# A change to a kernel

A Trainium2 kernel in Tile. Each change is traced through the code before it is run; then its result is given, and at the end why.

## The inputs

From the reference program:

~~~python
kernel_name = 'mk_conv_attn_hybrid_d2_conv_nchw128_5bd47a'
~~~

The reference program's inputs, by name, type and shape:

~~~text
x: float32 [16, 128, 64, 64]
L0_conv_W_in: float32 [128, 512]
L0_conv_conv_w: float32 [256, 4]
L0_conv_conv_b: float32 [256]
L0_conv_W_xproj: float32 [256, 40]
L0_conv_W_dt: float32 [8, 256]
L0_conv_b_dt: float32 [256]
L0_conv_A_log: float32 [256, 16]
L0_conv_D_param: float32 [256]
L0_conv_W_out: float32 [256, 128]
L1_attn_W_kv: float32 [2048, 128]
L1_attn_q_proj: float32 [8, 128]
L1_ffn_gate_w: float32 [64, 128]
L1_ffn_gate_b: float32 [64]
L1_ffn_weight1: float32 [64, 129, 512]
L1_ffn_weight2: float32 [64, 513, 128]
~~~

## The kernel

This version passes the check below. Parts that the changes do not touch are left out, as marked.

~~~python
from contextlib import ExitStack
import concourse.bass as bass
import concourse.tile as tile
from concourse import mybir
from concourse.masks import make_identity
from concourse._compat import with_exitstack
F32 = mybir.dt.float32
BF16 = mybir.dt.bfloat16
AF = mybir.ActivationFunctionType
ALU = mybir.AluOpType
PSUM = bass.MemoryType.PSUM
DRAM = bass.MemoryType.DRAM
P = 128
L = 512
NEG = -3.0e38
# ... lines 16 to 23 left out
def bc(ap, shape):
    return ap.to_broadcast(list(shape))
@with_exitstack
def conv_attn_hybrid(ctx: ExitStack, tc: tile.TileContext, x, w_in, conv_w, conv_b, w_xproj, w_dt, b_dt,
                     a_log, d_param, w_out, w_kv, q_proj, gate_w, gate_b, weight1, weight2, out):
    nc = tc.nc
    NB, C, HH, WW = x.shape
    T = HH * WW
    NBLK = T // L
    CB = L // P
    NCH = T // P
    DI = w_in.shape[1] // 2
    NH2 = DI // P
    R, N = w_dt.shape[0], a_log.shape[1]
    NX = R + 2 * N
    KC = conv_w.shape[1]
    HD = q_proj.shape[0]
    E = gate_w.shape[0]
# ... lines 42 to 45 left out
    assert C == P and O == P and NH2 == 2 and T % L == 0 and 2 * E == P and NB % 2 == 0 and NB <= 32
    x_f = x.rearrange("b c h w -> b c (h w)")
    out_f = out.rearrange("b c h w -> b c (h w)")
    dram = ctx.enter_context(tc.tile_pool(name="dram", bufs=1, space=DRAM))
# ... lines 50 to 52 left out
    o_d = dram.tile([NB, E, O], F32, name="o_d")
    const = ctx.enter_context(tc.tile_pool(name="const", bufs=1))
    ident = const.tile([P, P], F32, name="ident")
    make_identity(nc, ident)
    ones = const.tile([P, P], F32, name="ones")
    nc.gpsimd.memset(ones, 1.0)
    mean_w = const.tile([P, P], F32, name="mean_w")
    nc.gpsimd.memset(mean_w, 1.0 / C)
    eps = const.tile([P, 1], F32, name="eps")
    nc.gpsimd.memset(eps, 1e-5)
# ... lines 63 to 69 stand in the diff
        cmat = wp.tile([P, P], F32, name="cmat")
        nc.vector.tensor_tensor(cmat, ident, mean_w, ALU.subtract)
        identb = [wp.tile([P, P], BF16, name=f"identb{u}") for u in range(2)]
        nc.vector.tensor_copy(identb[0], ident)
        for u in range(2):
            nc.vector.tensor_copy(identb[1][:, bass.ts(u, 64)], ident[:, bass.ts(1 - u, 64)])
        minusb = wp.tile([P, P], BF16, name="minusb")
        nc.vector.tensor_scalar(minusb, ident, -1.0, None, ALU.mult)
        ident_hd = wp.tile([P, P], F32, name="ident_hd")
        nc.vector.tensor_scalar(ident_hd, ident, float(HD), None, ALU.mult)
# ... lines 80 to 89 left out
        wx = wp.tile([P, NH2, NX], F32, name="wx")
        wdt = wp.tile([R, DI], F32, name="wdt")
        wo = wp.tile([P, NH2, C], F32, name="wo")
        a_neg = wp.tile([P, NH2, N], F32, name="a_neg")
        cb = wp.tile([P, NH2], F32, name="cb")
        bdt = wp.tile([P, NH2], F32, name="bdt")
        dpar = wp.tile([P, NH2], F32, name="dpar")
        wk = wp.tile([P, HD, P], F32, name="wk")
        wv = wp.tile([P, HD, P], F32, name="wv")
        q1 = wp.tile([P, 4, 2, CB, 32], F32, name="q1")
        e1 = wp.tile([P, CB * 4, 2, 32], F32, name="e1")
        lh = wp.tile([P, L], BF16, name="lh")
        rh = wp.tile([P, 4, L], BF16, name="rh")
# ... lines 103 to 108 stand in the diff
        nc.vector.memset(negc, NEG)
        nc.vector.memset(q1, 0.0)
        nc.vector.memset(e1, 0.0)
        nc.vector.memset(carry, 0.0)
        nc.vector.memset(lh, 0.0)
        for u in range(2):
            rows = slice(64 * u, 64 * u + 64)
            nc.vector.tensor_reduce(negc[rows, :], ident[rows, 64 * u + 12 : 64 * u + 15], mybir.AxisListType.X, ALU.add)
        nc.vector.tensor_scalar(lh, lh, negc, None, ALU.subtract)
        nc.vector.memset(rh, 0.0)
        for x in range(4):
            for u in range(2):
                rows = slice(64 * u, 64 * u + 64)
                nc.vector.tensor_reduce(negc[rows, :], ident[rows, 64 * u + 3 * x : 64 * u + 3 * x + 3],
                                        mybir.AxisListType.X, ALU.add)
            nc.vector.tensor_scalar(rh[:, x, :], rh[:, x, :], negc, None, ALU.subtract)
        for c in range(CB):
            nc.vector.tensor_reduce(negc, ident.rearrange("p (j r) -> p r j", r=32)[:, c : c + 6 : 5, :],
                                    mybir.AxisListType.XY, ALU.add)
            nc.vector.tensor_scalar(off[:, c : c + 1], negc, 1.0, -OFF, ALU.subtract, ALU.mult)
        nc.vector.memset(negc, NEG)
        nc.sync.dma_start(wz, w_in[:, DI:])
        nc.sync.dma_start(wx, w_xproj.rearrange("(a p) j -> p a j", p=P))
        nc.sync.dma_start(wdt, w_dt)
        nc.sync.dma_start(wo, w_out.rearrange("(a p) j -> p a j", p=P))
        nc.sync.dma_start(a_neg, a_log.rearrange("(a p) n -> p a n", p=P))
        with nc.allow_non_contiguous_dma(reason="three small vectors"):
            nc.sync.dma_start(cb, conv_b.rearrange("(a p) -> p a", p=P))
            nc.sync.dma_start(bdt, b_dt.rearrange("(a p) -> p a", p=P))
            nc.sync.dma_start(dpar, d_param.rearrange("(a p) -> p a", p=P))
        nc.scalar.activation(a_neg, a_neg, AF.Exp)
        nc.vector.tensor_scalar(a_neg, a_neg, -1.0, None, ALU.mult)
        with tc.tile_pool(name="prep", bufs=1) as prep:
# ... lines 142 to 146 left out
            mask_ps = ps.tile([P, L], F32, tag="ps", name="mask_ps")
# ... lines 148 to 153 left out
            for k in range(KC):
                nc.vector.tensor_tensor(wc[:, k, :], wxs, cw[:, :, k], ALU.mult)
            qn = prep.tile([HD, P], F32, name="qn")
            nc.sync.dma_start(qn, q_proj)
            qt_ps = ps.tile([P, L], F32, tag="ps", name="qt_ps")
            nc.tensor.transpose(qt_ps[:, :HD], qn, ident[:HD, :HD])
            for g in range(2):
                for c in range(CB):
                    nc.vector.tensor_copy(q1[:, :, g, c, 5 * g + c], qt_ps[:, 4 * g : 4 * g + 4])
            kvn = prep.tile([P, HD, 2, C], F32, name="kvn")
            nc.sync.dma_start(kvn, w_kv.rearrange("(h d two) c -> d h two c", h=HD, two=2))
            for j, dst in ((0, wk), (1, wv)):
                for g in range(HD // 4):
                    tp = ps.tile([P, 4, P], F32, tag="ps", name="kvt_ps")
                    for h in range(4):
                        nc.tensor.transpose(tp[:, h, :], kvn[:, 4 * g + h, j, :], ident)
                    nc.vector.tensor_copy(dst[:, bass.ts(g, 4), :], tp)
        xp = st.enter_context(tc.tile_pool(name="xp", bufs=1))
        xsp = st.enter_context(tc.tile_pool(name="xsp", bufs=2))
# ... lines 173 to 179 stand in the diff
        vp_ = st.enter_context(tc.tile_pool(name="vp", bufs=2))
        a1 = st.enter_context(tc.tile_pool(name="a1", bufs=1))
        stp = st.enter_context(tc.tile_pool(name="stp", bufs=2))
        bcd = st.enter_context(tc.tile_pool(name="bcd", bufs=3, space=DRAM))
        NK = NB * NBLK
        blocks, gn, res, att = {}, {}, {}, {}
        def load_exp():
            tc.keep_in_program_order(nc.scalar.preload_act_table_set(EXP_LN))
        def softplus(out_, in_, bias):
            ACT.activation(out_, in_, AF.Softplus, bias=bias)
        def bank(name):
            return ps.tile([P, L], F32, tag="ps", name=name)
        def short(name):
            return tmp.tile([P, L], F32, tag="tmp", name=name)
        def gn_load(b, i):
            if i == 0:
                gn[b] = dict(stats=stp.tile([P, NBLK, 6], F32, tag="stats", name="stats"))
            t = short("xs")
            SP.dma_start(t, x_f[b, :, bass.ts(i, L)])
            gn[b]["t"] = t
        def gn_stats(b, i):
            DVE.bn_stats(gn[b]["stats"][:, i, :], gn[b]["t"])
        def gn_end(b, part):
            w = gn[b]
            if part == 0:
                w["mv"] = stp.tile([P, 2], F32, tag="mv", name="mv")
                w["gs"] = stp.tile([P, 5], F32, tag="gs", name="gs")
                DVE.bn_aggr(w["mv"], w["stats"].rearrange("p a b -> p (a b)"))
            mv, gs = w["mv"], w["gs"]
            if part == 1:
                w["gp"] = bank("gn_ps")
                PE.matmul(w["gp"][:, 0:1], gmat, mv[:, 0:1], start=True, stop=True)
                ACT.copy(gs[:, 0:1], w["gp"][:, 0:1])
            if part == 2:
                DVE.tensor_tensor(gs[:, 1:2], mv[:, 0:1], gs[:, 0:1], ALU.subtract)
                DVE.scalar_tensor_tensor(gs[:, 1:2], gs[:, 1:2], gs[:, 1:2], mv[:, 1:2], ALU.mult, ALU.add)
            if part == 3:
                w["gp"] = bank("gn_ps2")
                PE.matmul(w["gp"][:, 0:1], gmat, gs[:, 1:2], start=True, stop=True)
                ACT.activation(gs[:, 2:3], w["gp"][:, 0:1], AF.Ln, bias=eps)
                ACT.activation(gs[:, 3:4], gs[:, 2:3], AF.Exp, scale=-0.5)
            if part == 4:
                DVE.tensor_scalar(gs[:, 4:5], gs[:, 0:1], gs[:, 3:4], -1.0, ALU.mult, ALU.mult)
# ... lines 223 to 233 left out
        def norm_block(k):
            w = blocks[k]
            t, gs = w["xb"], gn[w["b"]]["gs"]
            t = t[:, KC - 1 :] if w["i"] == 0 else t
            ACT.activation(t, t, AF.Identity, bias=gs[:, 4:5], scale=gs[:, 3:4])
        def conv(k, a):
            w = blocks[k]
            pt = w[f"xs{a}"] = bank("xs_ps")
            for t in range(KC):
                PE.matmul(pt, wc[:, t, bass.ts(a, P)], w["xb"][:, t : t + L], start=(t == 0), stop=(t == KC - 1))
        def conv_silu(k):
            w = blocks[k]
            xc = w["xc"] = mp.tile([P, NH2, L], F32, tag="xc", name="xc")
            for a in range(NH2):
# ... lines 248 to 254 stand in the diff
                ACT.activation(z[:, a, :], pt, AF.Silu)
        def xproj(k):
            w = blocks[k]
            pt = bank("dbl_ps")
            for a in range(NH2):
                PE.matmul(pt[:NX, :], wx[:, a, :], w["xc"][:, a, :], start=(a == 0), stop=(a == NH2 - 1))
            dbl = w["dbl"] = m1.tile([NX, L], F32, tag="dbl", name="dbl")
            ACT.copy(dbl, pt[:NX, :])
        def store_bc(k):
            w = blocks[k]
            w["bcs"] = bcd.tile([2 * N, L], F32, tag="bcs", name="bcs")
# ... lines 266 to 276 stand in the diff
            DVE.tensor_tensor(du, w["delta"], w["xc"], ALU.mult)
        def skip(k):
            xc = blocks[k]["xc"]
            for a in range(NH2):
                ACT.activation(xc[:, a, :], xc[:, a, :], AF.Copy, scale=dpar[:, a : a + 1])
        def load_bc(k, n):
            w = blocks[k]
            t = w["bc", n] = bcp.tile([P, 2, L], F32, tag="bc", name="bct")
            SP.dma_start(t, w["bcs"][n : n + N + 1 : N, :].partition_broadcast(P))
        def decay(k, n):
            w = blocks[k]
            da = w["da", n] = dap.tile([P, NH2, L], F32, tag="da", name="da")
            for a in range(NH2):
                ACT.activation(da[:, a, :], w["delta"][:, a, :], AF.Exp, scale=a_neg[:, a, n : n + 1])
        def product(k, n):
            w = blocks[k]
            bx = w["bx"] = bps.tile([P, NH2, L], F32, tag="bx", name="bx")
            DVE.tensor_tensor(bx, w["du"], bc(w["bc", n][:, 0:1, :], [P, NH2, L]), ALU.mult)
        def scan(k, n, between):
            w = blocks[k]
            b, i = w["b"], w["i"]
            if n == 0 and i == 0:
                gn[b]["state"] = stp.tile([P, N, NH2], F32, tag="state", name="state")
            bt, da, bx = w.pop(("bc", n)), w["da", n], w.pop("bx")
            h = w["h", n] = hp_.tile([P, NH2, L], F32, tag="h", name="h")
            for a in range(NH2):
                if a:
                    between(n)
                DVE.tensor_tensor_scan(h[:, a, :], da[:, a, :], bx[:, a, :],
                                       0.0 if i == 0 else gn[b]["state"][:, n, a : a + 1], ALU.mult, ALU.add)
            POOL.tensor_tensor(da, h, bc(bt[:, 1:2, :], [P, NH2, L]), ALU.mult)
        def add_pair(k, n):
            w = blocks[k]
            POOL.dma_start(w["da", n], w.pop(("da", n - 1)), accum_op=ALU.add)
        def keep_state(k, n):
            w = blocks[k]
            h = w.pop(("h", n))
            if w["i"] < NBLK - 1:
                POOL.tensor_copy(gn[w["b"]]["state"][:, n, :], h[:, :, L - 1])
        def add_y(k, n):
# ... lines 317 to 322 left out
            for c in range(L // P):
                for a in range(NH2):
                    PE.matmul(w["y"][:, c, bass.ts(a, P)], src[:, a, bass.ts(c, P)], ident,
# ... lines 326 to 332 left out
        def turn_y(k):
            w = blocks[k]
            for a in range(NH2):
                yb = w[f"yb{a}"] = bank("yb_ps")
                for c in range(L // P):
                    PE.transpose(yb[:, bass.ts(c, P)], w["yt"][:, c, bass.ts(a, P)], ident)
        def gate(k):
            w = blocks[k]
            for a in range(NH2):
                DVE.tensor_tensor(w["z"][:, a, :], w[f"yb{a}"], w["z"][:, a, :], ALU.mult)
# ... lines 343 to 345 left out
        def out_proj(k):
            w = blocks[k]
            w["o"] = bank("o_ps")
            for a in range(NH2):
                PE.matmul(w["o"], wo[:, a, :], w["z"][:, a, :], start=(a == 0), stop=False)
            PE.matmul(w["o"].rearrange("p (j i) -> p j i", j=L // HH), ident, tokens_of(w), start=False, stop=True)
        def load_residual(b, part):
            if part == 0:
                res[b] = xp.tile([P, T], F32, tag="xt", name="xt")
            SP.dma_start(res[b][:, bass.ts(part, T // 4)], x_f[b, :, bass.ts(part, T // 4)])
        def store_residual(b, part):
            SP.dma_start(t1_d[b, :, bass.ts(part, T // 4)], res[b][:, bass.ts(part, T // 4)])
        def put_back(k):
            w = blocks.pop(k)
            ACT.copy(tokens_of(w), w["o"].rearrange("p (j i) -> p j i", j=L // HH))
        def load_x(m, first=False):
# ... lines 362 to 367 left out
            SP.dma_start(s["x"], t1_d[b, :, bass.ts(i, L)])
        def ln_center(m):
            s = att[m]
            s["cen"] = bank("cen_ps")
            PE.matmul(s["cen"], cmat, s.pop("x"), start=True, stop=True)
        def ln_square(m):
            s = att[m]
            s["sq"] = short("sq")
            ACT.activation(s["sq"], s["cen"], AF.Square)
        def ln_var(m):
            s = att[m]
            s["var"] = bank("var_ps")
            PE.matmul(s["var"], mean_w, s.pop("sq"), start=True, stop=True)
        def ln_scale(m):
            s = att[m]
            s["rstd"] = short("rstd")
            ACT.activation(s["rstd"], s.pop("var"), AF.Ln, bias=eps)
            ACT.activation(s["rstd"], s["rstd"], AF.Exp, scale=-0.5)
        def ln_apply(m):
            s = att[m]
            s["xn"] = a1.tile([P, L], F32, tag="xn", name="xn", bufs=2)
            DVE.tensor_tensor(s["xn"], s.pop("cen"), s.pop("rstd"), ALU.mult)
        def key(m, h):
            s = att[m]
            kp = bank("k_ps")
            PE.matmul(kp, wk[:, h, :], s["xn"], start=True, stop=True)
            s["kt", h] = short("kt")
            ACT.activation(s["kt", h], kp, AF.Silu)
# ... lines 396 to 406 stand in the diff
            last = stp.tile([P, 32], F32, tag=f"last_{what}", name=f"last_{what}")
            DVE.transpose(last, local[:, P - 32 :])
            z = zs[what][m % 2]
# ... lines 410 to 416 stand in the diff
                                       last[:, 5 * g : 5 * g + 4], z[:, 5 * g : 5 * g + 1], op0, op1)
            back = stp.tile([P, 32], F32, tag=f"back_{what}", name=f"back_{what}")
            DVE.transpose(back, z)
            return back[:, 31:32]
# ... lines 421 to 433 stand in the diff
            ACT.activation(s["w"], s["x2"][:, 0, :], AF.Exp, scale=-1.0)
# ... lines 435 to 441 stand in the diff
            et = bank("et_ps")
            PE.transpose(et[:, :P], s.pop("w"), ident)
            src = et[:, :P].rearrange("p (j r) -> p r j", r=32)
            dst = e1.rearrange("p (c j) g q -> p c j g q", j=4)
            for g in range(2):
                ACT.copy(dst[:, :, :, g, 5 * g : 5 * g + 4],
                         bc(src[:, 5 * g : 5 * g + 4, :].unsqueeze(3), [P, CB, 4, CB]))
        def score_log(m):
            s = att[m]
            x = s["x2"]
            ACT.activation(x[:, 1, :], s.pop("sum"), AF.Ln, bias=s.pop("before"))
            s["parts"] = a1.tile([P, 3, 2, P], BF16, tag="parts", name="parts")
            ACT.copy(s["parts"][:, 0], x)
        def inverse(m):
            s = att[m]
            s["e"] = a1.tile([P, CB, P], F32, tag="e", name="e", bufs=2)
            for c in range(CB):
                ACT.activation(s["e"][:, c, :], s["x2"][:, 1, :], AF.Exp, bias=off[:, c : c + 1], scale=-1.0)
# ... lines 460 to 466 stand in the diff
        def split(m, part):
            s = att[m]
            ACT.copy(s["parts"][:, part], s["rest"][:, : 2 * P].rearrange("p (w s) -> p w s", s=P))
        def store_parts(m):
            s = att[m]
            s["pd"] = bcd.tile([P, 3, 2, P], BF16, tag="pd", name="pd")
            ACT.dma_start(s["pd"], s.pop("parts"))
        def spread_parts(m):
            s = att[m]
            pd = s.pop("pd").rearrange("p t w s -> t w p s")
# ... lines 477 to 483 left out
        def value(m, c, g):
            s = att[m]
            if g == 0:
                s["v", c] = vp_.tile([P, HD, P], F32, tag="v", name="v")
            hs = bass.ts(g, 4)
            vp = ps.tile([P, 4, P], F32, tag="ps", name="v_ps")
            PE.matmul(vp.rearrange("p h d -> p (h d)"), s["xn"][:, bass.ts(c, P)],
                      wv[:, hs, :].rearrange("p h d -> p (h d)"), start=True, stop=True)
            ACT.activation(s["v", c][:, hs, :], vp, AF.Silu)
        def weights(m, c):
            s = att[m]
            wm = s["wm", c] = a1.tile([P, 2, 2, 2, P], F32, tag="wm", name="wm", bufs=2)
            rp = [bank("w_ps") for _ in range(2)]
            for u in range(2):
                rows = slice(64 * u, 64 * u + 64)
                PE.matmul(rp[u], lh[rows, bass.ts(c, P)], rh[rows, :, bass.ts(c, P)], start=True, stop=True)
            for u in range(2):
                for x in range(2):
                    at, to = slice(64 * (u ^ x), 64 * (u ^ x) + 64), slice(64 * x, 64 * x + 64)
                    n = 64 * x + 64
                    PE.matmul(rp[u].rearrange("p (h t) -> p h t", t=P)[to, :, :n], identb[u][at, to],
                              bc(maskb[u][at, :n].unsqueeze(1), [64, 4, n]), start=False, stop=True, skip_group_check=True)
            for u in range(2):
                ACT.activation(wm[:, u].rearrange("p q g t -> p (q g t)"), rp[u], AF.Exp)
# ... lines 508 to 514 stand in the diff
                PE.matmul(s["o"][:, cols], v[:, h, :], wm[:, j // 2, j % 2, g, :], start=(c % 2 == 0 and h == 0),
                          stop=(h == HD - 1), skip_group_check=True)
            cp = s["cp", c] = bank("carry_ps")
            first = m % NBLK == 0 and c == 0
            for g in range(2):
                for j in range(4):
                    PE.matmul(cp[32 * j : 32 * j + 32, :P], e1[:, 4 * c + j, g, :], v[:, 4 * g + j, :],
                              start=(g == 0), stop=(g == 1))
            if not first:
                PE.matmul(cp[:, :P], ident, carry[:, (c - 1) % 4, :], start=False, stop=True, skip_group_check=True)
        def carry_on(m, c):
            ACT.copy(carry[:, c, :], att[m].pop(("cp", c))[:, :P])
        def attend_before(m, c):
            s = att[m]
            if m % NBLK or c:
                PE.matmul(s["o"][:, bass.ts(c % 2, P)], carry[:, (c - 1) % 4, :], s["e"][:, c, :], start=False,
                          stop=True, skip_group_check=True)
        def add_x(m, half):
            s = att[m]
            PE.matmul(s["o"][:, : L // 2], ident_hd, s["x"][:, bass.ts(half, L // 2)], start=False, stop=True,
                      skip_group_check=True)
        def finish(m, half):
            b, i = divmod(m, NBLK)
            s = att[m] if half == 0 else att.pop(m)
            xs = s["x"][:, bass.ts(half, L // 2)]
# ... lines 540 to 546 stand in the diff
            nonlocal made
            for _ in range(count):
                if made < len(order) and made <= k * N + n + lead and order[made][0] in blocks \
                        and "delta" in blocks[order[made][0]]:
                    decay(*order[made])
                    made += 1
        for i in range(NBLK):
            gn_load(0, i)
            gn_stats(0, i)
        for i in range(2):
# ... lines 557 to 561 left out
        load_exp()
# ... lines 563 to 565 left out
        conv(0, 0)
        conv(0, 1)
        conv_silu(0)
        xproj(0)
        store_bc(0)
        delta(0)
        delta_x(0)
        load_exp()
        for n in range(LEAD_BC):
            load_bc(0, n)
        decays(0, 0, 6)
        for k in range(NK + LAG + 1):
            b, i = divmod(k, NBLK)
            cur = k if k < NK else None
            prev = k - 1 if 0 <= k - 1 < NK else None
            nxt = k + 1 if k + 1 < NK else None
            m = k - LAG if LAG <= k < NK + LAG else None
            mp_ = k - LAG - 1 if k > LAG else None
            mn = k - LAG + 1 if 0 <= k - LAG + 1 < NK else None
# ... lines 585 to 587 left out
            def between(n):
# ... lines 589 to 595 left out
                if n == 15 and nxt is not None:
                    delta_x(nxt)
            def beside(n):
                if n == 0:
                    if mp_ is not None:
                        attend_before(mp_, 1)
                        add_x(mp_, 0)
                    if m is not None:
                        key(m, 0), key(m, 1), key(m, 2)
                    if mp_ is not None:
                        finish(mp_, 0)
                    if prev is not None:
                        add_y(prev, N - 3)
                if n == 1:
# ... lines 610 to 612 left out
                    if prev is not None:
                        add_y(prev, N - 2)
                        add_y(prev, N - 1)
                    if nxt is not None:
                        norm_block(nxt)
                    if cur is not None:
                        skip(cur)
                    if prev is not None:
                        take_y(prev)
                if n == 2:
                    if m is not None:
                        key(m, 5), key(m, 6), key(m, 7)
                    if prev is not None:
                        turn_y(prev)
                    if cur is not None:
                        add_y(cur, -1)
                if n == 3:
                    if m is not None:
                        score(m, 1)
                    if prev is not None:
                        gate(prev)
                    if mp_ is not None:
                        for x in range(4, 8):
                            value(mp_, x // 2, x % 2)
                if n == 4:
                    load_exp()
                    if m is not None:
# ... lines 640 to 708 stand in the diff
                        load_block(k + 2, ACT)
# ... lines 710 to 752 stand in the diff
                        load_bc(*order[later])
                    scan(cur, n, between)
                    keep_state(cur, n)
                    if n % 2 and n < N - 2:
                        add_pair(cur, n)
                else:
# ... lines 759 to 771 stand in the diff
                if n == 13 and k + 2 < NK:
                    no_tokens(k + 2)
                if n == 10 and m is not None:
                    spread_parts(m)
                if n == 12 and m is not None:
                    load_x(m)
    ff = ctx.enter_context(tc.tile_pool(name="ff", bufs=1))
    pooled = ff.tile([P, E, 32], F32, name="pooled")
    nc.gpsimd.memset(pooled, 0.0)
    with ExitStack() as st:
        PE, DVE, ACT, POOL, SP = (InOrder(tc, e) for e in (nc.tensor, nc.vector, nc.scalar, nc.gpsimd, nc.sync))
# ... lines 783 to 785 left out
        xps = st.enter_context(tc.tile_pool(name="rxps", bufs=2, space=PSUM))
        lps = st.enter_context(tc.tile_pool(name="rlps", bufs=1, space=PSUM))
        sps = st.enter_context(tc.tile_pool(name="rsps", bufs=1, space=PSUM))
        acc = st.enter_context(tc.tile_pool(name="racc", bufs=1, space=PSUM))
        big = st.enter_context(tc.tile_pool(name="big", bufs=2))
        tsp = st.enter_context(tc.tile_pool(name="tsp", bufs=12))
        xnp = st.enter_context(tc.tile_pool(name="xnp", bufs=LATE + 3))
        rp_ = st.enter_context(tc.tile_pool(name="rp", bufs=2))
        def bank():
            return sps.tile([P, CB, P], F32, tag="s", name="s_ps")
        cmat = rp_.tile([P, P], F32, name="cmat2", bufs=1)
        DVE.tensor_tensor(cmat, ident, mean_w, ALU.subtract)
        gn = rp_.tile([E, C], F32, name="gn", bufs=1)
        SP.dma_start(gn, gate_w)
        gb = rp_.tile([P, 1], F32, name="gb", bufs=1)
        for j in range(2):
            SP.dma_start(gb[j * E : (j + 1) * E, :], gate_b.unsqueeze(1))
        gt_ps = bank()
        PE.transpose(gt_ps[:, 0, :E], gn, ident[:E, :E])
        gt = rp_.tile([P, E], F32, name="gt", bufs=1)
        DVE.tensor_copy(gt, gt_ps[:, 0, :E])
        gc_ps = bank()
        PE.matmul(gc_ps[:, 0, :E], cmat, gt, start=True, stop=True)
        gtc = rp_.tile([P, E], F32, name="gtc", bufs=1)
        DVE.tensor_copy(gtc, gc_ps[:, 0, :E])
# ... lines 811 to 813 left out
        def load_tokens(it):
            p, i = divmod(it, NBLK)
            w = blk[it] = {}
            w["t"] = [tsp.tile([P, L], F32, tag="t", name="t") for _ in range(2)]
            for j in range(2):
                SP.dma_start(w["t"][j], t2_d[2 * p + j, :, bass.ts(i, L)])
        def turn(it):
            w = blk[it]
            w["x"] = xps.tile([P, CB, 2, P], F32, tag="x", name="x_ps")
            for c in range(CB):
                for j in range(2):
                    PE.transpose(w["x"][:, c, j, :], w["t"][j][:, bass.ts(c, P)], ident)
        def logits(it):
            w = blk[it]
            w["l"] = lps.tile([P, NG, E], F32, tag="l", name="l_ps")
            for c in range(CB):
                for j in range(2):
                    PE.matmul(w["l"][:, 2 * c + j, :], w["t"][j][:, bass.ts(c, P)], gtc, start=True, stop=True)
            w.pop("t")
        def stats(it):
# ... lines 834 to 836 left out
            for g in range(NG):
                DVE.bn_stats(s6[:, g, :], w["x"][:, g // 2, g % 2, :])
            for g in range(NG):
                DVE.bn_aggr(mv[:, g, :], s6[:, g, :])
# ... lines 841 to 846 left out
        def shifts(it):
            w = blk[it]
            nm = w["nm"] = rp_.tile([P, NG], F32, tag="nm", name="nm", bufs=3)
            DVE.scalar_tensor_tensor(nm, w.pop("mv")[:, :, 0], -1.0, w["rs"], ALU.mult, ALU.mult)
        def scale_logits(it):
            w = blk[it]
            w["ls"] = rp_.tile([P, NG, E], F32, tag="ls", name="ls")
            DVE.tensor_tensor(w["ls"], w.pop("l"), bc(w["rs"].unsqueeze(2), [P, NG, E]), ALU.mult)
        def turn_logits(it):
# ... lines 856 to 861 left out
            lp = bank()
            for c in range(CB):
                PE.transpose(lp[:, c, :], ls[:, bass.ts(c, P)], ident)
            ACT.activation(pair[p]["lg"][:, bass.ts(i, L)], lp.rearrange("p c t -> p (c t)"), AF.Identity, bias=gb)
# ... lines 866 to 872 left out
        def largest_of(it):
            p, i = divmod(it, NBLK)
            if i % 2:
                DVE.max(pair[p]["top4"][:, i // 2, :], pair[p]["lg"][:, bass.ts(i // 2, 2 * L)])
        def choose(p, part):
            w = pair[p]
            if part == 0:
                top = rp_.tile([P, 8], F32, tag="top", name="top")
                DVE.max(top, w["top4"].rearrange("p a b -> p (a b)"))
                neg = rp_.tile([P, 1], F32, tag="neg", name="neg")
                DVE.tensor_scalar(neg, top[:, 0:1], -1.0, None, ALU.mult)
# ... lines 884 to 887 left out
                DVE.match_replace(out=w["rep"], in_to_replace=top, in_values=w["lg"], imm_value=NEG)
            elif part == 1:
                DVE.reciprocal(w["den"], w["den"])
                DVE.tensor_tensor(w["rep"], w["rep"], w["lg"], ALU.not_equal)
            else:
                cols = bass.ts(part - 2, T // 2)
                DVE.scalar_tensor_tensor(w["g"][:, cols], w["g"][:, cols], w["den"], w["rep"][:, cols], ALU.mult,
                                         ALU.mult)
                SP.dma_start(g_d[p, :, cols], w["g"][:, cols])
        def turn_chosen(it):
            p, i = divmod(it, NBLK)
            w = blk[it]
            gp = bank()
            for c in range(CB):
                PE.transpose(gp[:, c, :], pair[p]["g"][:, i * L + c * P : i * L + (c + 1) * P], ident)
            w["gt"] = rp_.tile([P, CB, P], F32, tag="gT", name="gT")
            ACT.copy(w["gt"], gp)
        def pool_chosen(it):
            p, i = divmod(it, NBLK)
            w = blk.pop(it)
            if i == 0:
                pair[p]["pl"] = acc.tile([P, L], F32, tag="pl", name="pl")
            pl = pair[p]["pl"]
            for c in range(CB):
                for j in range(2):
                    PE.matmul(pl[j * E : (j + 1) * E, :P], w["gt"][:, c, j * E : (j + 1) * E], w["xn"][:, c, j, :],
                              start=(i == 0 and c == 0), stop=(i == NBLK - 1 and c == CB - 1))
            if i == NBLK - 1:
                ps = pair[p]["ps"] = rp_.tile([P, P], F32, tag="pls", name="pls")
                ACT.copy(ps, pl[:, :P])
        def turn_pooled(p):
            tp = acc.tile([P, L], F32, tag="plt", name="plt")
            PE.transpose(tp[:, :P], pair.pop(p)["ps"], ident)
            DVE.tensor_copy(pooled[:, :, 2 * p : 2 * p + 2], tp[:, :P].rearrange("p (j e) -> p e j", j=2))
# ... lines 922 to 950 left out
    with ExitStack() as st:
        ps = st.enter_context(tc.tile_pool(name="eps", bufs=2, space=PSUM))
        wpool = st.enter_context(tc.tile_pool(name="ew", bufs=4))
        ep = st.enter_context(tc.tile_pool(name="ep", bufs=1))
        hp = st.enter_context(tc.tile_pool(name="hp", bufs=2))
# ... lines 956 to 961 left out
        nc.vector.tensor_copy(sel, bc(ident[:E, :E].unsqueeze(2), [E, E, 32]))
        for e0 in range(0, E, EG):
# ... lines 964 to 977 left out
            for k in range(NHB):
                nc.tensor.transpose(tps[:, k, :], hs[:, bass.ts(k, P)], ident)
# ... lines 980 to 992 left out
    with ExitStack() as st:
        ps = st.enter_context(tc.tile_pool(name="cps", bufs=4, space=PSUM))
        cp = st.enter_context(tc.tile_pool(name="cp", bufs=2))
        for pr in range(NB // 2):
            on = cp.tile([P, O], F32, tag="on", name="on")
# ... lines 998 to 1000 left out
            for j in range(2):
# ... lines 1002 to 1005 left out
                for i in range(NBLK):
                    sl = bass.ts(i, L)
                    fp = ps.tile([P, L], F32, tag="ps", name="f_ps")
                    nc.tensor.matmul(fp, on[rows, :], g[rows, sl], start=True, stop=True)
                    nc.vector.tensor_tensor(t[:, sl], t[:, sl], fp, ALU.add)
# ... lines 1011 to 1031 left out
~~~

## The check

Each version is built for the chip and then run in the instruction-level simulator with its race detector on. The run must end, and the outputs must be finite and agree with the reference within bounds. A version can fail by a data race, a semaphore race, a deadlock, NaN or inf, wrong values, a read of memory that it has not written, or a refusal by the build. The simulator fills memory that was never written with NaN and refuses most reads of bytes that still belong to an earlier tile. Tile gives a tile its slot at its first write; tiles of one tag take their slots in the order in which the code first writes them, while other ready work may be reordered; a deadlock over slots is found when the kernel is built.

## Change 1, to the kernel above

~~~diff
--- before.py
+++ after.py
@@ -63,7 +63,7 @@
     with ExitStack() as st:
         wp = st.enter_context(tc.tile_pool(name="wp", bufs=1))
         ps = st.enter_context(tc.tile_pool(name="ps", bufs=3, space=PSUM))
-        acc = st.enter_context(tc.tile_pool(name="acc", bufs=1, space=PSUM))
+        bank1 = st.enter_context(tc.tile_pool(name="bank1", bufs=1, space=PSUM))
         yps = st.enter_context(tc.tile_pool(name="yps", bufs=1, space=PSUM))
         bps = st.enter_context(tc.tile_pool(name="bps", bufs=1, space=PSUM))
         PE, DVE, ACT, POOL, SP = (InOrder(tc, e) for e in (nc.tensor, nc.vector, nc.scalar, nc.gpsimd, nc.sync))
@@ -103,6 +103,8 @@
         off = wp.tile([P, CB], F32, name="off")
         carry = wp.tile([P, L // P, P], F32, name="carry")
         negc = wp.tile([P, 1], F32, name="negc")
+        shared = bank1.tile([P, L], F32, name="shared")
+        nc.vector.memset(shared, 0.0)
         zs = {what: [wp.tile([P, 32], F32, name=f"z_{what}{a}") for a in range(2)] for what in ("max", "sum")}
         for z in (*zs["max"], *zs["sum"]):
             nc.gpsimd.memset(z, 0.0)
@@ -173,7 +175,7 @@
         xbp = st.enter_context(tc.tile_pool(name="xbp", bufs=2))
         mp = st.enter_context(tc.tile_pool(name="mp", bufs=2))
         m1 = st.enter_context(tc.tile_pool(name="m1", bufs=1))
-        dap = st.enter_context(tc.tile_pool(name="dap", bufs=13))
+        dap = st.enter_context(tc.tile_pool(name="dap", bufs=12))
         hp_ = st.enter_context(tc.tile_pool(name="hp", bufs=2))
         bcp = st.enter_context(tc.tile_pool(name="bcp", bufs=5))
         tmp = st.enter_context(tc.tile_pool(name="tmp", bufs=6))
@@ -248,7 +250,7 @@
                 ACT.activation(xc[:, a, :], w[f"xs{a}"], AF.Silu, bias=cb[:, a : a + 1])
         def gate_silu(k):
             w = blocks[k]
-            z = w["z"] = m1.tile([P, NH2, L], F32, tag="z", name="z")
+            z = w["z"] = m1.tile([P, NH2, L], F32, tag="z", name="z", bufs=2)
             for a in range(NH2):
                 pt = bank("z_ps")
                 PE.matmul(pt, wz[:, bass.ts(a, P)], w["xb"][:, KC - 1 :], start=True, stop=True)
@@ -266,11 +268,12 @@
             ACT.dma_start(w["bcs"], w["dbl"][R:, :])
         def delta(k):
             w = blocks[k]
-            d = w["delta"] = mp.tile([P, NH2, L], F32, tag="delta", name="delta")
+            w["delta"] = mp.tile([P, NH2, L], F32, tag="delta", name="delta")
+            pt = [bank("dt_ps") for _ in range(NH2)]
             for a in range(NH2):
-                pt = bank("dt_ps")
-                PE.matmul(pt, wdt[:, bass.ts(a, P)], w["dbl"][:R, :], start=True, stop=True)
-                softplus(d[:, a, :], pt, bdt[:, a : a + 1])
+                PE.matmul(pt[a], wdt[:, bass.ts(a, P)], w["dbl"][:R, :], start=True, stop=True)
+            for a in range(NH2):
+                softplus(w["delta"][:, a, :], pt[a], bdt[:, a : a + 1])
         def delta_x(k):
             w = blocks[k]
             du = w["du"] = m1.tile([P, NH2, L], F32, tag="du", name="du")
@@ -396,11 +399,11 @@
         def score(m, g):
             s = att[m]
             if g == 0:
-                s["s"] = acc.tile([P, L], F32, tag="acc", name="s_ps")
+                s["s"] = shared[:, 2 * P : 3 * P]
             kt = [s.pop(("kt", 4 * g + j)) for j in range(4)]
             for c in range(CB):
                 for j in range(4):
-                    PE.matmul(s["s"][32 * j : 32 * j + 32, :P], q1[:, j, g, c, :], kt[j][:, bass.ts(c, P)],
+                    PE.matmul(s["s"][32 * j : 32 * j + 32, :], q1[:, j, g, c, :], kt[j][:, bass.ts(c, P)],
                               start=(g == 0 and c == 0), stop=(g == 1 and c == CB - 1))
         def from_chunks(m, what, local, first, op0, op1, data):
             b, i = divmod(m, NBLK)
@@ -410,7 +413,7 @@
             if i == 0:
                 DVE.memset(z[:, 0:10:5], first)
             else:
-                DVE.tensor_copy(z[:, 0:10:5], gn[b][what][:, 4:14:5])
+                DVE.tensor_reduce(z[:, 0:10:5], gn[b][what][:, 4:14:5].unsqueeze(2), mybir.AxisListType.X, ALU.max)
             gn[b][what] = z
             for g in range(2):
                 DVE.tensor_tensor_scan(z[:, 5 * g + 1 : 5 * g + 5], bc(data[:, 0:1], [P, CB]),
@@ -421,13 +424,13 @@
         def score_max(m):
             s = att[m]
             s["mx"] = a1.tile([P, P], F32, tag="mx", name="mx")
-            DVE.tensor_tensor_scan(s["mx"], bc(negc, [P, P]), s["s"][:, :P], NEG, ALU.max, ALU.max)
+            DVE.tensor_tensor_scan(s["mx"], bc(negc, [P, P]), s["s"], NEG, ALU.max, ALU.max)
         def score_less(m):
             s = att[m]
             mx = s.pop("mx")
             before = from_chunks(m, "max", mx, NEG, ALU.max, ALU.max, negc)
             x = s["x2"] = a1.tile([P, 2, P], F32, tag="x2", name="x2")
-            DVE.scalar_tensor_tensor(x[:, 0, :], mx, before, s["s"][:, :P], ALU.max, ALU.subtract)
+            DVE.scalar_tensor_tensor(x[:, 0, :], mx, before, s["s"], ALU.max, ALU.subtract)
         def score_exp(m):
             s = att[m]
             s["w"] = a1.tile([P, P], F32, tag="w", name="w")
@@ -435,7 +438,7 @@
         def score_sum(m):
             s = att[m]
             s["sum"] = a1.tile([P, P], F32, tag="sum", name="sum")
-            DVE.tensor_tensor_scan(s["sum"], bc(ones[:, 0:1], [P, P]), s["w"], 0.0, ALU.mult, ALU.add)
+            DVE.tensor_tensor_scan(s["sum"], s["w"], shared[:, 3 * P :], 0.0, ALU.add, ALU.add)
             s["before"] = from_chunks(m, "sum", s["sum"], 0.0, ALU.mult, ALU.add, ones)
         def turn_weights(m):
             s = att[m]
@@ -460,7 +463,7 @@
         def rest(m, part):
             s = att[m]
             if part == 1:
-                s["rest"] = bank("rest_ps")
+                s["rest"] = shared
                 PE.matmul(s["rest"][:, : 2 * P], ident, s["x2"].rearrange("p w s -> p (w s)"), start=True, stop=False)
             PE.matmul(s["rest"][:, : 2 * P], minusb, s["parts"][:, part - 1].rearrange("p w s -> p (w s)"), start=False,
                       stop=True, skip_group_check=part > 1)
@@ -508,7 +511,7 @@
         def attend(m, c):
             s = att[m]
             if c % 2 == 0:
-                s["o"] = acc.tile([P, L], F32, tag="acc", name="ao_ps")
+                s["o"] = shared
             cols, v, wm = bass.ts(c % 2, P), s.pop(("v", c)), s.pop(("wm", c))
             for h in range(HD):
                 g, j = divmod(h, 4)
@@ -540,7 +543,7 @@
             ACT.activation(xs, s["o"][:, : L // 2], AF.Copy, scale=1.0 / HD)
             ACT.dma_start(t2_d[b, :, i * L + half * (L // 2) : i * L + (half + 1) * (L // 2)], xs)
         LAG = NBLK + 1
-        LEAD, LEAD_BC = 8, 3
+        LEAD, LEAD_BC = 7, 3
         order = [(k, n) for k in range(NK) for n in range(N)]
         made = 0
         def decays(k, n, count, lead=LEAD):
@@ -640,69 +643,59 @@
                         score_max(m)
                     if mp_ is not None:
                         weights(mp_, 2)
+                    if nxt is not None:
+                        conv(nxt, 0)
+                    decays(k, n, 2)
                     if ends is not None:
                         gn_end(ends, 1)
                 if n == 5:
                     if mp_ is not None:
                         attend(mp_, 2)
+                    if m is not None:
+                        score_exp(m)
+                    if mp_ is not None:
+                        carry_on(mp_, 2)
+                        attend_before(mp_, 2)
+                    if mp_ is not None:
                         weights(mp_, 3)
-                    if m is not None:
-                        score_exp(m)
-                    if prev is not None:
-                        out_proj(prev)
+                    decays(k, n, 2)
+                if n == 6:
+                    if nxt is not None:
+                        conv(nxt, 1)
+                    if mp_ is not None:
+                        attend(mp_, 3)
+                        attend_before(mp_, 3)
+                        add_x(mp_, 1)
                     decays(k, n, 2)
                     if mp_ is not None:
-                        carry_on(mp_, 2)
-                if n == 6:
-                    if mp_ is not None:
-                        attend(mp_, 3)
-                        attend_before(mp_, 2)
-                    if nxt is not None:
-                        conv(nxt, 0)
-                    decays(k, n, 2)
-                    if prev is not None:
-                        put_back(prev)
-                    if mp_ is not None:
                         carry_on(mp_, 3)
+                        finish(mp_, 1)
                     if ends is not None:
                         gn_end(ends, 3)
                 if n == 7:
-                    if mp_ is not None:
-                        attend_before(mp_, 3)
-                        add_x(mp_, 1)
                     if m is not None:
                         score_log(m)
                         rest(m, 1)
                     decays(k, n, 2)
                     if m is not None:
                         split(m, 1)
+                        inverse(m)
                     if nxt is not None:
-                        conv(nxt, 1)
-                    if m is not None:
+                        conv_silu(nxt)
+                    if m is not None:
+                        turn_weights(m)
                         rest(m, 2)
-                        inverse(m)
-                    if mp_ is not None:
-                        finish(mp_, 1)
-                    if m is not None:
                         split(m, 2)
                         store_parts(m)
-                    if nxt is not None:
-                        conv_silu(nxt)
                     if ends is not None:
                         gn_end(ends, 4)
                 if n == 8:
-                    if m is not None:
-                        turn_weights(m)
-                        value(m, 0, 0)
                     if nxt is not None:
                         xproj(nxt)
                         store_bc(nxt)
                     if m is not None:
-                        value(m, 0, 1)
+                        value(m, 0, 0), value(m, 0, 1)
                 if n == 9:
-                    if mn is not None:
-                        ln_center(mn)
-                        ln_square(mn)
                     if cur is not None:
                         gate_silu(cur)
                     if k + 2 < NK:
@@ -710,43 +703,50 @@
                     if m is not None:
                         value(m, 1, 0), value(m, 1, 1)
                 if n == 10:
+                    if nxt is not None:
+                        delta(nxt)
+                    if prev is not None:
+                        out_proj(prev)
+                    load_exp()
+                    if prev is not None:
+                        put_back(prev)
+                if n == 11:
+                    if m is not None:
+                        weights(m, 0)
+                    decays(k, n, 2)
+                if n == 12:
+                    if m is not None:
+                        attend(m, 0)
+                        attend_before(m, 0)
+                        carry_on(m, 0)
+                        weights(m, 1)
+                    decays(k, n, 2)
+                if n == 13:
+                    if mn is not None:
+                        ln_center(mn)
+                        ln_square(mn)
+                    if m is not None:
+                        attend(m, 1)
+                    decays(k, n, 2)
+                    if m is not None:
+                        carry_on(m, 1)
+                if n == 14:
                     if mn is not None:
                         ln_var(mn)
-                    if nxt is not None:
-                        delta(nxt)
-                    load_exp()
-                    if mn is not None:
                         ln_scale(mn)
-                if n == 12:
-                    if m is not None:
-                        weights(m, 0)
-                if n == 13:
-                    if m is not None:
-                        attend(m, 0)
-                        attend_before(m, 0)
-                        weights(m, 1)
                     decays(k, n, 2)
-                    if m is not None:
-                        carry_on(m, 0)
-                if n == 14:
+                if n == 15:
                     if mn is not None:
                         ln_apply(mn)
-                    if m is not None:
-                        attend(m, 1)
-                    decays(k, n, 2)
-                    if m is not None:
-                        carry_on(m, 1)
-                if n == 15:
                     if stat is not None:
                         gn_stats(*stat)
+                    decays(k, n, 2)
             for n in range(N):
                 if cur is not None:
                     product(cur, n)
                 if ends is not None and n == 2:
                     gn_end(ends, 0)
                 beside(n)
-                if n in (4, 11, 12, 15):
-                    decays(k, n, 2)
                 if cur is not None:
                     later = k * N + n + LEAD_BC
                     if later < NK * N:
@@ -759,13 +759,11 @@
                     between(n)
                 if cur is not None and n >= 4 and n % 2 == 0:
                     add_y(cur, n - 3)
-                if 8 <= n <= 11 and i == 0 and prev is not None:
-                    store_residual(b - 1, n - 8)
-                if 14 <= n <= 15 and i == 0 and cur is not None:
-                    load_residual(b, n - 14)
-                if n < 2 and i == 1 and cur is not None:
-                    load_residual(b, n + 2)
-                if n == 7 and mn is not None:
+                if 12 <= n and i == 0 and prev is not None:
+                    store_residual(b - 1, n - 12)
+                if 2 <= n <= 5 and i == 1 and cur is not None:
+                    load_residual(b, n - 2)
+                if n == 10 and mn is not None:
                     load_x(mn, True)
                 if n == 8 and stat is not None:
                     gn_load(*stat)
~~~

### Trace

1. The hunks in order.
 - Pool `acc` becomes `bank1`, still one PSUM bank.
 - A permanent tile `shared` [P, L] is made in `bank1` and zeroed by VectorE.
 - `dap` goes from 13 to 12 buffers, and tag `z` from 1 to 2.
 - `delta` takes both PSUM banks before its two softplus calls.
 - Scores live in `shared[:, 2P:3P]`, and `rest` and `attend` use columns 0 to 2P.
 - `from_chunks` copies two columns with a reduce.
 - `score_sum` scans against `shared[:, 3P:]`.
 - `LEAD` is 7.
 - The schedule in `beside` and the moves of residual and `x` loads are rewritten.

2. Space. A `da` tile takes 2*512*4 = 4096 bytes per partition, and so does a `z` tile. The first loses one and the second gains one, so the sum is unchanged. PSUM keeps the same number of banks: `[P, L]` fp32 is 2048 bytes.

3. Does anything dirty the zero columns 3P to 4P? The writers of `shared` are:
 - the score matmul, into 2P:3P;
 - `attend` and `attend_before`, at `bass.ts(c % 2, P)`, so 0:2P;
 - `add_x`, into `: L // 2`, that is 256 = 2P;
 - `rest`, into `: 2 * P`.
 None reaches 3P. A matmul with start clears the written-bits over the bank and quadrants but not the data, as the Trainium skill's PSUM page states. The zeros of `nc.vector.memset(shared, 0.0)` therefore remain readable.

4. Does the new scan compute the same sum? The old form was `1*state + w`; the new one is `(w + state) + 0`. The initial value is 0.0 in both. Only one tensor input, `shared[:, 3P:]`, is in PSUM, and `s["w"]` is in SBUF, so the one-PSUM-input rule holds. In `score_max` and `score_less` the PSUM input is also single.

5. Can one group's start wipe bits that another group still needs? Trace one k:
 - n=0: `attend_before(mp_,1)`, `add_x(mp_,0)`, `finish(mp_,0)` close the first half of mp_.
 - `score(m,0)` is in left-out lines; it pops kt 0 to 3, and key 2 is only made at n=0, so it follows that step's keys. `score(m,1)` is at n=3.
 - `score_max` is at n=4. `score_less` must run before `score_exp` at n=5, so it precedes or sits beside `attend(mp_,2)`.
 - n=5: `attend(mp_,2)` starts on columns 0:P. Bits of 2P:3P are cleared, but the score group ended at n=3 and is only read.
 - n=5, 6: `attend_before(mp_,2)` adds on 0:P. `attend(mp_,3)` has start False on P:2P, whose bits are clear, so h=0 overwrites and h=1 to 7 add. `attend_before(mp_,3)` and `add_x(mp_,1)` then add.
 - n=6: `finish(mp_,1)` reads. n=7: `rest(m,1)` starts on 0:2P, `split` reads, `rest(m,2)` adds, `split` reads.
 - n=12: `attend(m,0)` starts; n=13: `attend(m,1)`. The group stays open until n=0 of the next k, and nothing else writes `shared` in 14, 15 or before `add_x`.
 If the left-out `score(m,0)` came ahead of `add_x(mp_,0)`, the sums would break, but the printed n=0 body has no score call and its keys 0 to 2 are not enough. No group is cut.

6. Bank collisions and order inside `shared`: one tile is read by VectorE and ScalarE and written by TensorE. Tile orders any same-bank pair of engines within a tensor, so disjoint columns are covered too.

7. Carries. `attend_before(m,0)` at n=12 reads `carry[:,3]`, written by `carry_on(mp_,3)` at n=6. `attend(m,1)` reads `carry[:,0]`, written at n=12. `attend_before(mp_,1)` at the next n=0 reads `carry[:,0]` still. `attend(mp_,2)` at n=5 reads `carry[:,1]` from n=13. `attend_before(mp_,3)` reads `carry[:,2]` from n=5. All sources are written first and not overwritten. `finish(mp_,1)` pops `att`, and `carry_on(mp_,3)` stands just above it.

8. Do the three `ps` slots deadlock, now that `conv(nxt,0)` is held from n=4 to n=7?
 - n=4: `weights` takes 2, conv 1: 3. The gn bank comes after, when the Exp frees the weights.
 - n=5: conv plus carry bank is 2; `carry_on` frees it before `weights(mp_,3)`: 3.
 - n=6: two conv banks plus one carry bank: 3; `carry_on` precedes `gn_end(ends,3)`.
 - n=7: `rest` takes no bank now; `conv_silu` frees both before `turn_weights` takes one.
 - n=10: delta takes 2, `out_proj` 1, with `put_back` after.
 - n=13 to 15: cen 1, carry 1, then var 1.
 Every release stands before the allocation that needs it. Lines 589 to 595 are left out; the calls they must hold for scores use no bank in the printed functions.

9. Decays with `LEAD` 7 and 12 slots. In steady state indices 0 to 6 exist at n=0. n=4 makes 7, 8; n=5 makes 9, 10; n=6 makes 11, 12; n=7 makes 13, 14 (limit 14). n=11 makes 15 and 16, with `delta(nxt)` set at n=10. n=12 makes 17, 18; n=13 makes 19, 20; n=14 makes 21; n=15 makes 22. Scan 15 finds its tile. For the first k, six are ready, and 6 and 7 come at n=4. At the peak, n=14 making 21: 14 to 21 are 8 tiles, plus 13, 12 still under its DMA, and 11 until `add_y`: 11. That fits 12.

10. `z`: `gate_silu(cur)` at n=9 writes while `z` of prev waits for `out_proj(prev)` at n=10. The second buffer covers it; the older one was freed at n=10 of the previous k.

11. Residual tile, one slot. At i=0 `put_back(prev)` is at n=10, stores at n=12 to 15, so the stored data is complete. `load_residual(b, 0..3)` at i=1, n=2 to 5 precedes `out_proj` of block (b,0) at i=1, n=10. `load_x(mn, True)` at n=10 runs after `beside(10)`, so after `put_back`. At i=0 it precedes the store of its own batch; how lines 362 to 367 feed block 0 is left out. Should block 0 come straight from `res`, `ln_center` at n=13 reads it before the reload at i=1, n=2. For i=1 onward the stores are earlier in the code.

12. Remaining moves. `turn_weights` at n=7 rewrites `e1` after `attend(mp_,3)` at n=6. `weights(m,0)` at n=11 follows `spread_parts(m)`, at the end of n=10, and `weights(mp_,3)` read `lh` and `rh` at n=5. `xn` from n=15 is read at the next n=0. The tmp tag holds xs, x of mn, x of m, sq and rstd: at most 5 of 6.

13. The reduce: input `[P, 2, 1]`, output `[P, 2]`, max over one element. It gives columns 4 and 9 unchanged, in the signature already used for `negc`. `delta` writes each `pt[a]` before its softplus.

14. Weighing. No certain fault was found. The riskiest new access is `score_sum` reading `shared[:, 3 * P :]` in a bank that matmul starts keep clearing; it is closed by the memset together with the column limits of every writer. The residue is in the left-out lines. The forecast is a pass.

Verdict before the run: it passes the check (chance of passing: 85 in 100).

### Result

The version passed the check. It also gave the right result on a Trainium2 chip.

## Why change 1 passed

A near version deadlocked:

~~~text
DeadlockException: Deadlock detected!
Tile w_ps_3922 (needed by I-3924, InstMatmult from kernel.py::23) is waiting for a slot of tag 'ps' of pool 'ps' (bufs=3); all of that tag's slots are held by carry_ps_3911, cen_ps_3883, w_ps_3921.
Tile bct_4058 (needed by I-4059, InstDMACopy from kernel.py::23) is waiting for a slot of tag 'bc' of pool 'bcp' (bufs=5); all of that tag's slots are held by bct_3893, bct_3943, bct_3987, bct_4002, bct_4023.
If the tiles on a line above must be live at the same time, raise bufs= for their tag or give some of them another tag.
  line 1027, in kernel: with _tile.TileContext(nc) as tc:
~~~

From that version to this one:

~~~diff
--- before.py
+++ after.py
@@ -714,30 +714,29 @@
                     if m is not None:
                         weights(m, 0)
+                    decays(k, n, 2)
+                if n == 12:
+                    if m is not None:
+                        attend(m, 0)
+                        attend_before(m, 0)
+                        carry_on(m, 0)
+                        weights(m, 1)
+                    decays(k, n, 2)
+                if n == 13:
                     if mn is not None:
                         ln_center(mn)
                         ln_square(mn)
+                    if m is not None:
+                        attend(m, 1)
                     decays(k, n, 2)
-                if n == 12:
-                    if m is not None:
-                        attend(m, 0)
-                        attend_before(m, 0)
-                        weights(m, 1)
+                    if m is not None:
+                        carry_on(m, 1)
+                if n == 14:
                     if mn is not None:
                         ln_var(mn)
                         ln_scale(mn)
                     decays(k, n, 2)
-                    if m is not None:
-                        carry_on(m, 0)
-                if n == 13:
-                    if m is not None:
-                        attend(m, 1)
-                    decays(k, n, 2)
-                    if m is not None:
-                        carry_on(m, 1)
-                if n == 14:
+                if n == 15:
                     if mn is not None:
                         ln_apply(mn)
-                    decays(k, n, 2)
-                if n == 15:
                     if stat is not None:
                         gn_stats(*stat)
~~~

The place most likely to break is the three-slot tag `ps` around n = 11 to 14. `attend(m, 0)` takes a `carry_ps` bank, released only by the copy in `carry_on(m, 0)`. `weights` takes two banks at once, `rp = [bank("w_ps") for _ in range(2)]`. `cen_ps` is held from `ln_center` until `ln_apply`.

In this version `carry_on(m, 0)` stands before `weights(m, 1)`, and `ln_center(mn)` comes only at n = 13. So n = 12 needs one bank, then two. At n = 13 `cen_ps` takes the third slot, and the carry bank waits for the Exp that frees the weights, already ahead on the in-order ScalarE stream. At n = 14 cen and var make two.

The near version opened cen at n = 11 and put `carry_on(m, 0)` after `weights(m, 1)`: 1 + 1 + 2 = 4 banks for three slots. Its message names that set: `w_ps_3922` waits while `carry_ps_3911`, `cen_ps_3883` and `w_ps_3921` hold the slots. The releases of carry and cen stood later in program order than the blocked matmul. The `bct` line is likely a consequence of the stalled pipeline.

The slot limit comes from the code (`bufs=3`) and the message. The simulator and chip passes are two separate results here.

The trace in hindsight. Step 8 decided it, with "Every release stands before the allocation that needs it". The claim holds, but its list jumps from n=10 to n=13 and leaves out n = 11 and 12, the steps where the near version failed: two banks, then one, then two, all within three.

Step 12 is false: "The tmp tag holds xs, x of mn, x of m, sq and rstd" omits the keys, and x of mn and x of m are not in that tag: `load_x` takes them from the pool `xsp` or from `res`. `s["kt", h] = short("kt")` uses the same tag, and `score` pops four at once.

Steps 5, 8 and 11 leaned on left-out lines: where `score(m, 0)` and `score_less` stand, what `between` holds, and how block 0 of `load_x` is fed. The pass settles that those did not fail in the run. The decay counts of step 9, recounted, hold.

To carry over. When steps that take PSUM banks are moved between stages, add up the banks open at each stage including those held across stages, and check that each release precedes, in program order, the allocation that needs its slot.
